# A change to a kernel

A Trainium2 kernel in raw Bass. Each change is traced through the code before it is run; then its result is given, and at the end why.

## The inputs

From the reference program:

~~~python
kernel_name = 'mk_flamingo_gated_d2_seqx_r4_6a84ba'
~~~

The reference program's inputs, by name, type and shape:

~~~text
x: float32 [16, 128, 256]
ctx_1024: float32 [16, 128, 256]
mask_BxSxS2_ff1: float32 [16, 128, 128]
g_xattn: float32 [2]
g_ffn: float32 [2]
L0_xattn_igate_w: float32 [8, 768]
L0_xattn_igate_b: float32 [8]
L0_xattn_fgate_w: float32 [8, 768]
L0_xattn_fgate_b: float32 [8]
L0_xattn_ln_scale: float32 [256]
L0_ffn_router_w: float32 [8, 256]
L0_ffn_expert_bias: float32 [8]
L0_ffn_w1: float32 [8, 512, 256]
L0_ffn_w3: float32 [8, 512, 256]
L0_ffn_w2: float32 [8, 256, 512]
L0_ffn_sw1: float32 [2, 512, 256]
L0_ffn_sw3: float32 [2, 512, 256]
L0_ffn_sw2: float32 [2, 256, 512]
L1_xattn_Wq: float32 [256, 256]
L1_xattn_bq: float32 [256]
L1_xattn_Wk: float32 [256, 256]
L1_xattn_bk: float32 [256]
L1_xattn_Wv: float32 [256, 256]
L1_xattn_bv: float32 [256]
L1_ffn_router_w: float32 [16, 256]
L1_ffn_correction_bias: float32 [16]
L1_ffn_gate_w: float32 [16, 256, 64]
L1_ffn_up_w: float32 [16, 256, 64]
L1_ffn_down_w: float32 [16, 64, 256]
L1_ffn_shared_gate_w: float32 [512, 256]
L1_ffn_shared_up_w: float32 [512, 256]
L1_ffn_shared_down_w: float32 [256, 512]
~~~

## The kernel

This version passes the check below. Parts that the changes do not touch are left out, as marked.

~~~python
from contextlib import ExitStack
import math
import numpy as np
import concourse.bass as bass
from concourse import mybir
F32 = mybir.dt.float32
F32R = mybir.dt.float32r
U32 = mybir.dt.uint32
I32 = mybir.dt.int32
ALU = mybir.AluOpType
ACT = mybir.ActivationFunctionType
AX = mybir.AxisListType
ds = bass.ds
B, S, D = 16, 128, 256
KT = D // 128
T = B * S
CH = 4
NCH = B // CH
NH0, DH0 = 8, 32
NH1, DH1 = 16, 16
HID = 512
HT = HID // 128
# ... lines 23 to 42 left out
def norm_transpose(nc, tag, X, XNT, cst, XN=None, halves=None, beside=None,
                   products=None):
    half = CH // 2
    with ExitStack() as ctx:
        sb = lambda n, s, d=F32: ctx.enter_context(nc.sbuf_tensor(tag + n, s, d))
        sem = lambda n: ctx.enter_context(nc.semaphore(tag + n))
# ... lines 49 to 53 left out
        xn = XN if XN is not None else sb("xn", [128, B, D])
# ... lines 55 to 60 left out
        if beside is not None:
# ... lines 62 to 68 left out
        def _(dve):
            def finish(c):
                dve.wait_ge(std_ready, c + 1)
                dve.reciprocal(rstd[:, c * CH:(c + 1) * CH], std[:, c * CH:(c + 1) * CH])
                dve.drain()
                dve.scalar_tensor_tensor(shift[:, c * CH:(c + 1) * CH], mean_var[:, c * CH:(c + 1) * CH, 0], -1.0,
                                         rstd[:, c * CH:(c + 1) * CH], ALU.mult, ALU.mult).then_inc(rstd_ready, 1)
                for s in range(c * CH, c * CH + half):
                    last = dve.tensor_scalar(xn[:, s, :], X[:, s, :], mean_var[:, s, 0:1], rstd[:, s:s + 1],
                                             ALU.subtract, ALU.mult)
# ... lines 79 to 85 left out
            for c in range(NCH + 1):
                if c < NCH:
                    for s in range(c * CH, (c + 1) * CH):
                        dve.bn_stats(stats[:, s, :], X[:, s, :])
                    dve.drain()
                    for s in range(c * CH, (c + 1) * CH):
# ... lines 92 to 95 left out
                if c >= 2 and halves is not None:
                    low_halves(c - 2)
            if halves is not None:
                low_halves(NCH - 1)
        @block.tensor
        def _(pe):
            if products is not None:
                products.before(pe)
            for c in range(NCH + 1):
                if c < NCH:
# ... lines 106 to 109 left out
                    for k in range(KT):
                        for j in range(CH):
                            last = pe.transpose(turned[c % 2][k][:, j * 128:(j + 1) * 128],
                                                xn[:, c * CH + j, k * 128:(k + 1) * 128], cst[:, C_ID:C_ID + 128])
                    last.then_inc(turned_ready, 1)
                if c >= 1 and products is not None:
# ... lines 116 to 118 left out
        def _(act):
            def normalise(c):
                act.wait_ge(rstd_ready, c + 1)
                for s in range(c * CH + half, (c + 1) * CH):
                    last = act.activation(xn[:, s, :], X[:, s, :], ACT.Identity, bias=shift[:, s:s + 1],
                                          scale=rstd[:, s:s + 1])
                last.then_inc(xn_act, 1)
            def keep(c):
                act.wait_ge(turned_ready, c + 1)
                dst = XNT if halves is None else halves[0]
                for k in range(KT):
                    last = act.copy(dst[:, k, c * 512:(c + 1) * 512], turned[c % 2][k][:])
                last.then_inc(turned_free if halves is None else hi_ready, 1)
            for c in range(NCH + 2):
                if c < NCH:
                    act.wait_ge(var_ready, c + 1)
                    act.activation(std[:, c * CH:(c + 1) * CH], mean_var[:, c * CH:(c + 1) * CH, 1], ACT.Sqrt,
                                   bias=cst[:, C_EPS:C_EPS + 1]).then_inc(std_ready, 1)
                if 1 <= c <= NCH:
# ... lines 138 to 140 left out
class RouterLogits:
# ... lines 142 to 145 left out
    def chunk(self, pe, c):
        E = self.rw.shape[3]
        hi, lo = self.halves
        for s in range(c * CH, (c + 1) * CH):
            at = 2 * s * E
            for k in range(KT):
                tokens = slice(s * 128, (s + 1) * 128)
                pe.matmul(self.logits[:, at:at + 2 * E], hi[:, k, tokens], self.rw[:, :, k, :],
                          start=(s == 0 and k == 0), stop=False, skip_group_check=True)
                pe.matmul(self.logits[:, at:at + E], lo[:, k, tokens], self.rw[:, 0, k, :],
                          start=False, stop=(k == KT - 1), skip_group_check=True)
class GateProducts:
# ... lines 158 to 169 left out
    def products(self, pe, sequences, src, w, first, last):
        for s in sequences:
            for k in range(KT):
                pe.matmul(self.gate_ps[:, s * 16:(s + 1) * 16], src[:, k, s * 128:(s + 1) * 128], w[:, k, :],
                          start=(first and s == 0 and k == 0), stop=(last and k == KT - 1), skip_group_check=True)
# ... lines 175 to 177 left out
    def chunk(self, pe, c):
        self.products(pe, range(c * CH, (c + 1) * CH), self.XNT, self.wg, False, True)
def gates(nc, gate_ps, cst, bg, AT, ET, m_dram):
    with ExitStack() as ctx:
        sb = lambda n, s, d=F32: ctx.enter_context(nc.sbuf_tensor("g_" + n, s, d))
        sem = lambda n: ctx.enter_context(nc.semaphore("g_" + n))
# ... lines 184 to 209 left out
        def _(dve):
            dve.memset(ones[:], 1.0)
            dve.tensor_tensor(gate_tok[:].rearrange("p g s h -> p s g h"),
                              gate_ps[:, 0:256].rearrange("p (s g h) -> p s g h", s=B, g=2),
                              bg[:].rearrange("p (o g h) -> p o g h", o=1, g=2).broadcast_to([128, B, 2, NH0]),
# ... lines 215 to 219 left out
            dve.scalar_tensor_tensor(absf[:], fg, -1.0, fg, ALU.mult, ALU.max)
# ... lines 221 to 224 left out
            dve.tensor_tensor_scan(cs[:], ones[:], logf[:], 0.0, ALU.mult, ALU.add)
# ... lines 226 to 243 left out
def cell(nc, X, XNT, ctxT_all, ctx_dram, m_dram, cst, AT, ET, g_in, g_tanh, lns, ln_tanh,
         slots_blank):
    PAIRS = B // 2
    with ExitStack() as ctx:
        sb = lambda n, s, d=F32: ctx.enter_context(nc.sbuf_tensor("c_" + n, s, d))
        sem = lambda n: ctx.enter_context(nc.semaphore("c_" + n))
        two = lambda f, n, *a: [f(f"{n}{p}", *a) for p in range(2)]
        val = two(sb, "val", [128, CH, NH0, DH0])
# ... lines 252 to 257 left out
        h = sb("h", [128, B, D])
# ... lines 259 to 269 left out
        def wait(eng, counter, value):
            if value > 0:
                eng.wait_ge(counter, value)
        by_bank = lambda a: a.rearrange("p (r q k t) -> p r q k t", r=4, q=2, k=KT)
        @block.sync
        def _(sp):
            for i in range(PAIRS):
                wait(sp, expo_ready, i - 1)
                for q in range(2):
                    sp.dma_start(mrow[i % 2][:, q].rearrange("p k r t -> p (k r t)"),
                                 m_dram.rearrange("(b h) t -> b (h t)", b=B)[2 * i + q:2 * i + q + 1]
                                 .broadcast_to([128, NH0 * 128])).then_inc(m_loaded[i % 2], 16)
                if i < NCH:
                    wait(sp, v_ready, i - 1)
                    sp.dma_start(val[i % 2][:].rearrange("p s h d -> p s (h d)"),
                                 ctx_dram[i * CH:(i + 1) * CH].rearrange("s p d -> p s d")).then_inc(v_loaded[i % 2], 16)
            sp.wait_ge(slots_blank, 16)
        @block.gpsimd
        def _(pool):
            pool.memset(val1[:, :, :, DH0:DH0 + 1], 1.0)
            for c in range(NCH):
                pool.wait_ge(v_loaded[c % 2], 16 * (c // 2 + 1))
                pool.tensor_copy(val1[:, c * CH:(c + 1) * CH, :, 0:DH0].rearrange("p s h d -> p (s h) d"),
# ... lines 293 to 295 left out
        def _(pe):
            def scores(i):
                wait(pe, cmat_ready, i)
                for q in range(2):
                    tokens = slice((2 * i + q) * 128, (2 * i + q + 1) * 128)
                    for k in range(KT):
                        for r in range(4):
                            strip = slice(32 * r, 32 * r + 32)
                            at = r * 512 + (q * KT + k) * 128
                            last = pe.matmul(score[:, at:at + 128], ctxT_all[strip, k, tokens], XNT[strip, k, tokens],
                                             start=True, stop=True, skip_group_check=True)
                last.then_inc(score_ready, 1)
            def values(i):
                pe.wait_ge(cmat_ready, i + 1)
                pe.wait_ge(v_ready, 2 * i // CH + 1)
                wait(pe, h_ready, i - 1)
                for q in range(2):
                    for k in range(KT):
                        for r in range(4):
                            n = 4 * k + r
                            last = pe.matmul(pv[i % 2][:, q * 512 + n * 33:q * 512 + (n + 1) * 33], cmat[i % 2][:, q, k, r],
                                             val1[:, 2 * i + q, n], start=True, stop=True, skip_group_check=True)
# ... lines 318 to 339 left out
        def _(dve):
            def exponents(i):
                dve.wait_ge(m_loaded[i % 2], 32 * (i // 2 + 1))
                wait(dve, dmat_ready, i - 1)
                dve.tensor_tensor(expo[i % 2][:].rearrange("p q k r t -> p (q k r) t"),
                                  mrow[i % 2][:].rearrange("p q k r t -> p (q k r) t"),
                                  cst[:, C_PEN:C_PEN + 128].rearrange("p (o t) -> p o t", o=1).broadcast_to([128, 16, 128]),
                                  ALU.add).then_inc(expo_ready, 1)
            def weights(i):
# ... lines 349 to 351 left out
                for q in range(2):
                    last = dve.tensor_tensor(cmat[i % 2][:, q].rearrange("p k r t -> p r k t"),
                                             by_bank(score[:])[:, :, q],
                                             dmat[i % 2][:, q].rearrange("p k r t -> p r k t"), ALU.mult)
                last.then_inc(cmat_ready, 1)
            def finish(i):
# ... lines 358 to 367 left out
                for q in range(2):
                    last = dve.tensor_tensor(h[:, 2 * i + q, :].rearrange("p (h d) -> p h d", h=NH0), o[:, q, :, 0:DH0],
                                             rden[:, q].rearrange("p (h o) -> p h o", o=1).broadcast_to([128, NH0, DH0]),
                                             ALU.mult)
# ... lines 372 to 376 left out
            dve.tensor_scalar(ln_tanh[:], lns[:], g_tanh[:, 0:1], None, ALU.mult)
# ... lines 378 to 389 left out
            for s in range(B):
                dve.scalar_tensor_tensor(h[:, s, :], h[:, s, :], hmv[:, s, 0:1], ln_tanh[:], ALU.subtract, ALU.mult)
# ... lines 392 to 394 left out
            for s in range(B):
                dve.scalar_tensor_tensor(X[:, s, :], h[:, s, :], hrstd[:, s:s + 1], X[:, s, :], ALU.mult, ALU.add)
def attention(nc, X, XNT, ctxT_dram, mask_dram, w_dram, bq_dram, bv_dram, cst, tanh_col):
    HH = NH1 // 2
    with ExitStack() as ctx:
        sb = lambda n, s, d=F32: ctx.enter_context(nc.sbuf_tensor("a_" + n, s, d))
        sem = lambda n: ctx.enter_context(nc.semaphore("a_" + n))
        pb = lambda n: ctx.enter_context(nc.psum_tensor("a_" + n, [128, 512], F32))
        two = lambda f, n, *a: [f(f"{n}{p}", *a) for p in range(2)]
        w = sb("w", [128, 3, KT, D])
        bqk = sb("bqk", [128, 2, KT])
        bv = sb("bv", [128, D])
# ... lines 407 to 416 left out
        o_sb = sb("o_sb", [128, D])
        proj = pb("proj")
        score = [[pb(f"score{q}{k}") for k in range(2)] for q in range(2)]
        turned = two(pb, "turned")
        out_ps = pb("out_ps")
# ... lines 422 to 429 left out
        def wait(eng, counter, value):
            if not isinstance(value, int) or value > 0:
                eng.wait_ge(counter, value)
        def over(eng, body):
            body(0, 0)
            body(1, 1)
            with eng.Fori(0, (B - 4) // 2) as i:
# ... lines 437 to 440 left out
        tokens = lambda s: ds(s * 128, 128) if not isinstance(s, int) else slice(s * 128, (s + 1) * 128)
        bc = lambda a, n: a.rearrange("p (h o) -> p h o", o=1).broadcast_to([128, a.shape[1], n])
        rep = lambda a, n: a.rearrange("p (o t) -> p o t", o=1).broadcast_to([128, n, a.shape[1]])
        @block.sync
        def _(sp):
            sp.dma_start(w[:], w_dram.rearrange("w p k n -> p w k n")).then_inc(w_loaded, 16)
            sp.dma_start(bqk[:], bq_dram).then_inc(w_loaded, 16)
            sp.dma_start(bv[:], bv_dram.rearrange("(o n) -> o n", o=1).broadcast_to([128, D])).then_inc(w_loaded, 16)
            def load(s, p):
# ... lines 450 to 452 left out
                sp.dma_start(msk[p][:], mask_dram[ds(s, 1)].rearrange("o q k -> (o q) k")).then_inc(m_loaded[p], 16)
            over(sp, load)
        @block.tensor
        def _(pe):
# ... lines 457 to 498 left out
            def body(s, p, nth):
                first, end = isinstance(s, int) and s == 0, isinstance(s, int) and s == B - 1
# ... lines 501 to 503 left out
                if not first:
# ... lines 505 to 508 left out
                if not first:
# ... lines 510 to 514 left out
            with pe.Fori(0, (B - 4) // 2) as i:
# ... lines 516 to 522 left out
        def _(pool):
# ... lines 524 to 526 left out
            def prepare(s, p, nth):
                pool.wait_ge(m_loaded[p], nth * 16)
                wait(pool, score_free, 2 * s - 2)
                pool.tensor_tensor(msk1[p][:], msk[p][:], cst[:, C_ONE:C_ONE + 1].broadcast_to([128, 128]),
                                   ALU.subtract)
                pool.drain()
                pool.tensor_scalar(pen[p][:], msk1[p][:], 10000.0, None, ALU.mult).then_inc(pen_ready, 1)
                pool.wait_ge(qk_ready, s + 1)
                wait(pool, score_ready, 2 * s - 2)
                for q in range(KT):
                    pool.tensor_tensor(kbd[p][:, q], rep(kT[p][:, q], HH), bc(cst[:, C_BD1:C_BD1 + HH], 128),
                                       ALU.mult).then_inc(kbd_ready, 1)
# ... lines 539 to 544 left out
            with pool.Fori(0, (B - 2) // 2) as i:
# ... lines 546 to 586 left out
        def _(dve):
# ... lines 588 to 594 left out
            def soft(s, p, q):
# ... lines 596 to 600 left out
                for g in range(2):
                    last = dve.scalar_tensor_tensor(sc[p][q][:, 4 * g:4 * g + 4], rep(pen[p][:], 4), math.sqrt(DH1),
                                                    score[q][g][:].rearrange("p (h t) -> p h t", h=4),
                                                    ALU.mult, ALU.add)
                last.then_inc(score_free, 1)
                dve.drain()
                red = dve.tensor_reduce(mx[q][:], sc[p][q][:], AX.X, ALU.max)
# ... lines 608 to 612 left out
            def finish(s):
# ... lines 614 to 617 left out
                dve.tensor_scalar(rs2[:], rs[:], tanh_col, None, ALU.mult)
                dve.drain()
                dve.tensor_tensor(o_sb[:].rearrange("p (h d) -> p h d", h=NH1), o[:, :, 0:DH1], bc(rs2[:], DH1),
                                  ALU.mult).then_inc(out_free, 1)
                dve.drain()
                xs = X[:, ds(s, 1), :].rearrange("p o d -> p (o d)")
                dve.tensor_tensor(xs, xs, o_sb[:], ALU.add)
# ... lines 625 to 634 left out
def top1(dve, src, oh, mx, rev, shape):
    bc = lambda a: a.rearrange("p g (k o) -> p g k o", o=1).broadcast_to(shape)
    dve.tensor_reduce(mx, src, AX.X, ALU.max)
# ... lines 638 to 640 left out
    dve.tensor_tensor(oh, oh, rev, ALU.mult)
    dve.drain()
    dve.tensor_reduce(mx, oh, AX.X, ALU.max)
# ... lines 644 to 646 left out
def route0(nc, ps, bias_dram, cst, slots, slot_weight, tile_expert, tanh_col):
    with ExitStack() as ctx:
        sb = lambda n, s, d=F32: ctx.enter_context(nc.sbuf_tensor("r0_" + n, s, d))
        sem = lambda n: ctx.enter_context(nc.semaphore("r0_" + n))
# ... lines 651 to 664 left out
        def _(sp):
            sp.dma_start(eb[:], bias_dram.rearrange("(o n) -> o n", o=1).broadcast_to([128, E0])).then_inc(loaded, 16)
# ... lines 667 to 679 left out
        def _(dve):
            dve.wait_ge(loaded, 16)
            shape = [128, B, 1, E0]
            rev = cst[:, C_REV:C_REV + E0].rearrange("p (a b e) -> p a b e", a=1, b=1).broadcast_to(shape)
# ... lines 684 to 689 left out
            dve.tensor_tensor(lg[:], oh0[:],
                              eb[:].rearrange("p (a b e) -> p a b e", a=1, b=1).broadcast_to(shape), ALU.add)
            dve.drain()
            dve.tensor_reduce(m1[:], lg[:], AX.X, ALU.max)
            top1(dve, lg[:], oh0[:], scratch[:], rev, shape)
            dve.scalar_tensor_tensor(flat(l2), flat(oh0), -BIG, flat(lg), ALU.mult, ALU.add)
            dve.drain()
            dve.tensor_reduce(m2[:], l2[:], AX.X, ALU.max)
# ... lines 698 to 707 left out
            dve.tensor_scalar(slot_weight[:, :, 0:1], m2[:], tanh_col, None, ALU.mult)
            dve.drain()
            dve.tensor_tensor(slot_weight[:, :, 1:2], slot_weight[:, :, 0:1], e2[:], ALU.mult)
            dve.wait_ge(counts_ready, 1)
            cols = lambda a: a[:].rearrange("p e s -> p (e s)")
            dve.tensor_copy(cols(total), count_ps[:, 128:256])
            dve.drain()
            dve.tensor_tensor_scan(cols(running), cst[:, C_KEEP:C_KEEP + 128], cols(total), 0.0, ALU.mult, ALU.add)
            dve.drain()
            dve.tensor_tensor(over[:], running[:, :, B - 1:B].broadcast_to([128, E0, B]),
                              cst[:, C_STEP:C_STEP + B].rearrange("p (o j) -> p o j", o=1).broadcast_to([128, E0, B]),
                              ALU.is_gt)
            dve.drain()
            dve.tensor_reduce(ntile[:], over[:], AX.X, ALU.add)
            dve.drain()
            dve.tensor_tensor_scan(tile_end[:], cst[:, C_ONES:C_ONES + E0], ntile[:], 0.0, ALU.mult, ALU.add)
# ... lines 724 to 727 left out
            dve.scalar_tensor_tensor(running[:], base[:].rearrange("p (e o) -> p e o", o=1).broadcast_to([128, E0, B]),
                                     128.0, running[:], ALU.mult, ALU.add)
            dve.drain()
            dve.tensor_tensor(cols(pos), count_ps[:, 0:128], cols(running), ALU.add)
            dve.drain()
            for k, oh in enumerate((oh0, oh1)):
                dve.tensor_tensor(total[:].rearrange("p e s -> p s e") if k == 0 else over[:].rearrange("p e s -> p s e"),
                                  oh[:].rearrange("p s b e -> p s (b e)"), pos[:].rearrange("p e s -> p s e"), ALU.mult)
            dve.drain()
            for k, part in enumerate((total, over)):
                dve.tensor_reduce(slot_f[:, :, k:k + 1].rearrange("p s k -> p (s k)"), part[:].rearrange("p e s -> p s e"),
                                  AX.X, ALU.add)
            dve.tensor_tensor(ended[:], cst[0:1, C_TILE:C_TILE + NT].rearrange("p (i o) -> p i o", o=1)
                              .broadcast_to([1, NT, E0]),
                              tile_end[0:1, :].rearrange("p (o e) -> p o e", o=1).broadcast_to([1, NT, E0]), ALU.is_ge)
            dve.drain()
            dve.tensor_copy(slots[:], slot_f[:].rearrange("p s k -> p k s"))
            dve.tensor_reduce(expert_f[:], ended[:], AX.X, ALU.add)
# ... lines 746 to 749 left out
def routed_tiles(nc, W, w_dram, first_late, xg_dram, y_dram, tile_expert, cst):
    with ExitStack() as ctx:
        sb = lambda n, s, d=F32: ctx.enter_context(nc.sbuf_tensor("t_" + n, s, d))
        sem = lambda n: ctx.enter_context(nc.semaphore("t_" + n))
        pb = lambda n: ctx.enter_context(nc.psum_tensor("t_" + n, [128, 512], F32))
        two = lambda f, n, *a: [f(f"{n}{p}", *a) for p in range(2)]
        x = two(sb, "x", [128, D + 1])
        next_dest, dest = two(sb, "next_dest", [128, 1], I32), two(sb, "dest", [128, 1], I32)
        xT = two(sb, "xT", [128, KT, 128])
        act_g = two(sb, "act_g", [128, HID])
        hid = two(sb, "hid", [128, HID])
        hidT = two(sb, "hidT", [128, HT, 128])
        y = two(sb, "y", [128, D])
        gate, up, y_ps = two(pb, "gate"), two(pb, "up"), two(pb, "y_ps")
        x_turned, h_turned = pb("x_turned"), pb("h_turned")
# ... lines 765 to 767 left out
        silu_ready, hid_ready, ht_ready, hidT_ready = sem("silu_ready"), sem("hid_ready"), sem("ht_ready"), sem("hidT_ready")
# ... lines 769 to 771 left out
        def wait(eng, counter, value):
            if not isinstance(value, int) or value > 0:
                eng.wait_ge(counter, value)
        def over(eng, body):
# ... lines 776 to 778 left out
            with eng.Fori(0, pairs) as j:
# ... lines 780 to 785 left out
        def _(sp):
            def load(i, p, nth):
                wait(sp, xt_ready, i - 1)
                wait(sp, dest_ready, i - 1)
                sp.dma_start(x[p][:], xg_dram[ds(i * 128, 128), :]).then_inc(x_loaded[p], 16)
# ... lines 791 to 805 left out
        def _(pe):
# ... lines 807 to 813 left out
            def product(i, p, out, part, ready, e):
                if part == 0:
                    pe.wait_ge(xT_ready, i + 1)
                wait(pe, hid_ready, i - 1)
                for k in range(KT):
                    at = (part * KT + k) * HID
                    last = pe.matmul(out[p][:], xT[p][:, k], W[:, ds(e, 1), at:at + HID],
                                     start=(k == 0), stop=(k == KT - 1))
                last.then_inc(ready, 1)
            def turn_hidden(i, p):
                pe.wait_ge(hid_ready, i + 1)
                wait(pe, hidT_ready, i)
                for h in range(HT):
                    last = pe.transpose(h_turned[:, h * 128:(h + 1) * 128], hid[p][:, h * 128:(h + 1) * 128],
                                        cst[:, C_ID:C_ID + 128])
                last.then_inc(ht_ready, 1)
            def down(i, p, e):
                pe.wait_ge(hidT_ready, i + 1)
                wait(pe, y_ready, i - 1)
                for h in range(HT):
                    at = 2 * KT * HID + h * D
                    last = pe.matmul(y_ps[p][:, 0:D], hidT[p][:, h], W[:, ds(e, 1), at:at + D],
                                     start=(h == 0), stop=(h == HT - 1))
                last.then_inc(down_ready, 1)
            expert = lambda i: pe.value_load(tile_expert[0:1, ds(i, 1)], min_val=0, max_val=E0 - 1)
            def body(i, p, nth):
                e = expert(i)
                if inside(i, NT - 1):
                    e_next = expert(i + 1)
                    product(i + 1, 1 - p, gate, 0, gate_ready, e_next)
                turn_hidden(i, p)
                if inside(i, NT - 1):
                    product(i + 1, 1 - p, up, 1, up_ready, e_next)
# ... lines 847 to 852 left out
            product(0, 0, gate, 0, gate_ready, e0)
            product(0, 0, up, 1, up_ready, e0)
# ... lines 855 to 857 left out
        def _(act):
            def body(i, p, nth):
                act.wait_ge(gate_ready, i + 1)
                wait(act, hid_ready, i - 1)
                act.activation(act_g[p][:], gate[p][:], ACT.Silu).then_inc(silu_ready, 1)
# ... lines 863 to 867 left out
        def _(dve):
            def keep_x(i, p):
                dve.wait_ge(xt_ready, i + 1)
                wait(dve, up_ready, i - 1)
                dve.tensor_copy(xT[p][:].rearrange("p k t -> p (k t)"), x_turned[:, 0:D]).then_inc(xT_ready, 1)
                dve.tensor_copy(next_dest[p][:], x[p][:, D:D + 1].bitcast(I32)).then_inc(dest_ready, 1)
            def body(i, p, nth):
                dve.wait_ge(silu_ready, i + 1)
                dve.wait_ge(up_ready, i + 1)
                wait(dve, ht_ready, i - 1)
                dve.tensor_tensor(hid[p][:], act_g[p][:], up[p][:], ALU.mult).then_inc(hid_ready, 1)
# ... lines 879 to 884 left out
                dve.tensor_scalar(y[p][:], y_ps[p][:, 0:D], 1.0, None, ALU.mult)
# ... lines 886 to 890 left out
def combine(nc, X, y_dram, slot_weight):
    with ExitStack() as ctx:
        picked = ctx.enter_context(nc.sbuf_tensor("m_picked", [128, 2, B, D], F32))
        loaded = [[ctx.enter_context(nc.semaphore(f"m_loaded{c}{k}")) for k in range(2)] for c in range(NCH)]
        block = ctx.enter_context(nc.Block())
        @block.sync
        def _(sp):
            rows = y_dram[0:2 * T, :].rearrange("(k s p) d -> p k s d", k=2, s=B)
            for c in range(NCH):
                for k in range(2):
                    part = slice(c * CH, (c + 1) * CH)
                    sp.dma_start(picked[:, k, part, :], rows[:, k, part, :]).then_inc(loaded[c][k], 16)
        @block.vector
        def _(dve):
            for c in range(NCH):
                for k in range(2):
                    dve.wait_ge(loaded[c][k], 16)
                    for s in range(c * CH, (c + 1) * CH):
                        dve.scalar_tensor_tensor(X[:, s, :], picked[:, k, s, :], slot_weight[:, s, k:k + 1],
                                                 X[:, s, :], ALU.mult, ALU.add)
                    dve.drain()
def route1(nc, ps, beside, bias_dram, cst, comb_dram):
    with ExitStack() as ctx:
        sb = lambda n, s, d=F32: ctx.enter_context(nc.sbuf_tensor("r1_" + n, s, d))
        sem = lambda n: ctx.enter_context(nc.semaphore("r1_" + n))
# ... lines 916 to 929 left out
        def _(sp):
            sp.dma_start(eb[:], bias_dram.rearrange("(o n) -> o n", o=1).broadcast_to([128, E1])).then_inc(loaded, 16)
# ... lines 932 to 952 left out
        def _(dve):
# ... lines 954 to 963 left out
            rev = lambda n, sh: cst[:, C_REV:C_REV + n].rearrange("p (a b e) -> p a b e", a=1, b=1).broadcast_to(sh)
            dve.tensor_tensor(sbias[:], sg[:], eb[:].rearrange("p (o e) -> p o e", o=1).broadcast_to([128, B, E1]),
                              ALU.add)
            dve.drain()
            dve.tensor_reduce(g1[:], in_groups(sbias), AX.X, ALU.max)
            top1(dve, in_groups(sbias), in_groups(oh), gtmp[:], rev(EPG, gshape), gshape)
            dve.scalar_tensor_tensor(flat(cur), flat(oh), -BIG, flat(sbias), ALU.mult, ALU.add)
            dve.drain()
            dve.tensor_reduce(g2[:], in_groups(cur), AX.X, ALU.max)
# ... lines 973 to 976 left out
            dve.scalar_tensor_tensor(flat(gs), flat(gsel), -BIG, flat(gs), ALU.mult, ALU.add)
# ... lines 978 to 981 left out
            dve.tensor_scalar(gs[:], gsel[:], 1.0, BIG, ALU.subtract, ALU.mult)
            dve.drain()
            dve.tensor_tensor(in_groups(cur), in_groups(sbias),
                              gs[:].rearrange("p s (g o) -> p s g o", o=1).broadcast_to(gshape), ALU.add)
            dve.drain()
            for s in range(B):
                dve.max(largest[:, s, :], cur[:, s, :])
            dve.drain()
            dve.memset(largest[:, :, 4:8], -BIG)
            dve.drain()
            for s in range(B):
                dve.match_replace(oh[:, s, :], largest[:, s, :], cur[:, s, :], BIG)
            dve.drain()
            dve.scalar_tensor_tensor(in_groups(sel), in_groups(oh), BIG,
                                     gsel[:].rearrange("p s (g o) -> p s g o", o=1).broadcast_to(gshape),
                                     ALU.is_equal, ALU.mult)
            dve.drain()
            dve.tensor_tensor(sel[:], sel[:], sg[:], ALU.mult)
            dve.drain()
            dve.tensor_reduce(one[:], whole(sel), AX.X, ALU.add)
            dve.drain()
            dve.tensor_scalar(one2[:], one[:], 1e-20, None, ALU.add)
            dve.drain()
            dve.reciprocal(one[:], one2[:])
            dve.drain()
            dve.tensor_tensor(comb[:].rearrange("p e s -> p s e"), sel[:], one[:].broadcast_to([128, B, E1]),
                              ALU.mult).then_inc(comb_ready, 1)
            dve.wait_ge(turned_ready, 1)
            dve.tensor_copy(combT[:].rearrange("p x t -> p (x t)"), ps2[:, 0:256]).then_inc(combT_ready, 1)
class Split:
    def __init__(self, ctx, nc, tag, one):
        self.one = one
        self.jobs = []
        self.loaded = [ctx.enter_context(nc.semaphore(f"{tag}_loaded{p}")) for p in range(3)]
        self.done = ctx.enter_context(nc.semaphore(tag + "_done"))
    def add(self, src, raw, hi, lo, slot, nth, after):
        self.jobs.append((src, raw, hi, lo, slot, nth, after))
    def part(self, jobs):
        return SplitPart(self, jobs)
class SplitPart:
    def __init__(self, split, jobs):
        self.split, self.jobs = split, jobs
    def sync(self, sp):
        for n in self.jobs:
            src, raw, hi, lo, slot, nth, after = self.split.jobs[n]
            if after:
                sp.wait_ge(self.split.done, after)
            sp.dma_start(raw, src).then_inc(self.split.loaded[slot], 16)
    def pool(self, pool):
        for n in self.jobs:
            src, raw, hi, lo, slot, nth, after = self.split.jobs[n]
            pool.wait_ge(self.split.loaded[slot], 16 * nth)
            pool.tensor_tensor(hi, raw, self.split.one.broadcast_to([128, raw.shape[1]]), ALU.mult)
            pool.drain()
            pool.tensor_tensor(lo, raw, hi.bitcast(F32), ALU.subtract).then_inc(self.split.done, 1)
class BesideShared:
    def __init__(self, ctx, nc, XN, W, w_dram, first_late, under_tokens, xg_dram, slots, home, slots_blank):
        self.home, self.slots_blank = home, slots_blank
        self.XN, self.W, self.w_dram, self.first_late, self.under_tokens = XN, W, w_dram, first_late, under_tokens
        self.xg_dram, self.slots = xg_dram, slots
        self.scattered = ctx.enter_context(nc.semaphore("e_scattered"))
        self.w_loaded = ctx.enter_context(nc.semaphore("e_w_loaded"))
    def pool(self, pool):
        pool.wait_ge(self.slots_blank, 16)
        for k in range(2):
            if k > 0:
                pool.wait_ge(self.scattered, 16 * k * B)
            pool.tensor_copy(self.XN[:, :, D:D + 1].bitcast(I32), self.home[:, k, :].rearrange("p (s o) -> p s o", o=1))
            pool.drain()
            for s in range(B):
                pool.indirect_dma_start(self.xg_dram, bass.IndirectOffsetOnAxis(ap=self.slots[:, k, s:s + 1], axis=0),
                                        self.XN[:, s, :], None).then_inc(self.scattered, 16)
        pool.wait_ge(self.scattered, 16 * 2 * B)
    def sync(self, sp):
        for e in range(self.under_tokens, self.first_late):
            sp.dma_start(self.W[:, e, :], self.w_dram[NSH0 + e]).then_inc(self.w_loaded, 16)
        sp.wait_ge(self.scattered, 16 * 2 * B)
        for e in range(self.under_tokens):
            sp.dma_start(self.W[:, e, :], self.w_dram[NSH0 + e]).then_inc(self.w_loaded, 16)
        sp.wait_ge(self.w_loaded, 16 * self.first_late)
# ... lines 1062 to 1082 stand in the diff
        if comb_dram is not None:
            cb_loaded, cb_used = [sem(f"cb_loaded{p}") for p in range(2)], [sem(f"cb_used{p}") for p in range(2)]
        block = ctx.enter_context(nc.Block())
        gate_cols = lambda k, ht: slice(k * HID + ht * 128, k * HID + (ht + 1) * 128)
# ... lines 1087 to 1106 stand in the diff
        if extra is not None:
            @block.gpsimd
            def _(pool):
                extra.pool(pool)
        @block.tensor
        def _(pe):
            pe.sem_inc(h_used, 2)
            def gate_up(c, n):
                b, ht, q = n // HT, n % HT, n % 2
                pe.wait_ge(gu_free, c * U + n + 1)
# ... lines 1117 to 1124 stand in the diff
                if n == 0:
# ... lines 1126 to 1135 stand in the diff
            def pair(c):
                units = [(par, n) for par in range(2) for n in range(U)]
                gate_up(c, 0)
                for (par, n), (last_par, last_n) in zip(units[1:], units):
                    gate_up(c + par, n)
                    down(c + last_par, last_par, last_n)
                down(c + 1, 1, U - 1)
            over_pairs(pe, pair)
        @block.scalar
        def _(act):
            def pair(c):
                for par in range(2):
                    for n in range(U):
# ... lines 1149 to 1155 stand in the diff
            over_pairs(act, pair)
        @block.vector
        def _(dve):
            dve.sem_inc(gu_free, 2)
            dve.sem_inc(y_free, 2)
            if comb_dram is not None:
                for p in range(2):
                    dve.sem_inc(cb_used[p], 1)
            def unit(c, n):
                b, ht, q = n // HT, n % HT, n % 2
# ... lines 1166 to 1190 stand in the diff
                for n in range(U):
                    unit(c, n)
                for n in range(U):
                    unit(c + 1, n)
                    if n == 1:
                        finish(c, 0)
                finish(c + 1, 1)
            over_pairs(dve, pair)
def program(nc, x, ctx_in, ctxT, mask, consts, token_homes, slot_homes, g_xattn, g_ffn, wg, bg_i, bg_f, ln_scale, rw0, eb0, w0,
            wqkv, bqk, bv, rw1, eb1, w1, out):
    m_dram = nc.dram_tensor("m_rows", (128, 128), F32, kind="Internal").ap()
    xg_dram = nc.dram_tensor("slot_tokens", (NT * 128, D + 1), F32, kind="Internal").ap()
    y_dram = nc.dram_tensor("outputs", (2 * T + NT * 128, D), F32, kind="Internal").ap()
    comb_dram = nc.dram_tensor("comb_rows", (E1, T), F32, kind="Internal").ap()
    with ExitStack() as ctx:
        sb = lambda n, s, d=F32: ctx.enter_context(nc.sbuf_tensor(n, s, d))
        X = sb("X", [128, B, D])
        cst = sb("cst", [128, C_END])
        g_in = sb("g_in", [128, 4])
        g_tanh = sb("g_tanh", [128, 4])
        lns = sb("lns", [128, D])
        ln_tanh = sb("ln_tanh", [128, D])
        home = sb("home", [128, 2, B], I32)
        flat = lambda a: a.rearrange("p k e -> p (k e)")
        slots_blank = ctx.enter_context(nc.semaphore("p_slots_blank"))
        home_loaded = ctx.enter_context(nc.semaphore("p_home_loaded"))
        ctx0 = ctx.enter_context(ExitStack())
        sb0 = lambda n, s, d=F32: ctx0.enter_context(nc.sbuf_tensor(n, s, d))
        XNT, AT, ET = sb0("XNT0", [128, KT, T]), sb0("AT", [128, 128]), sb0("ET", [128, 128])
        ctxT_all, wg_sb, bg_sb = sb0("ctxT_all", [128, KT, T]), sb0("wg_sb", [128, 3 * KT, 16]), sb0("bg_sb", [128, 16])
        blank, slot_home = sb0("blank", [128, NT, D + 1]), sb0("slot_home", [128, NT], I32)
        blank_ready = ctx0.enter_context(nc.semaphore("p_blank_ready"))
        gates_loaded = ctx0.enter_context(nc.semaphore("p_gates_loaded"))
        with nc.semaphore("p_loaded") as loaded, nc.Block() as block:
            @block.gpsimd
            def _(pool):
                pool.memset(blank[:], 0.0)
                pool.wait_ge(home_loaded, 16)
                pool.drain()
                pool.tensor_copy(blank[:, :, D:D + 1].bitcast(I32), slot_home[:].rearrange("p (i o) -> p i o", o=1)
                                 ).then_inc(blank_ready, 1)
            @block.sync
            def _(sp):
                sp.dma_start(X[:], x.rearrange("b p d -> p b d")).then_inc(loaded, 16)
                sp.dma_start(cst[:], consts).then_inc(loaded, 16)
                row = lambda a, n: a.rearrange("(o n) -> o n", o=1).broadcast_to([128, n])
                sp.dma_start(g_in[:, 0:2], row(g_xattn, 2)).then_inc(loaded, 16)
                sp.dma_start(g_in[:, 2:4], row(g_ffn, 2)).then_inc(loaded, 16)
                sp.dma_start(lns[:], row(ln_scale, D)).then_inc(loaded, 16)
                sp.dma_start(wg_sb[:], wg).then_inc(gates_loaded, 16)
                sp.dma_start(bg_sb[:, 0:8], row(bg_i, 8)).then_inc(gates_loaded, 16)
                sp.dma_start(bg_sb[:, 8:16], row(bg_f, 8)).then_inc(gates_loaded, 16)
                sp.dma_start(ctxT_all[:], ctxT).then_inc(gates_loaded, 16)
                sp.dma_start(home[:], token_homes).then_inc(loaded, 16)
                sp.dma_start(slot_home[:], slot_homes).then_inc(home_loaded, 16)
                sp.wait_ge(loaded, 96)
        with nc.psum_tensor("gates", [128, 512], F32) as gate_ps:
            beside = GateProducts(ctx0, nc, gate_ps, XNT, ctxT_all, wg_sb, gates_loaded,
                                  blank, blank_ready, xg_dram, slots_blank)
            norm_transpose(nc, "n0_", X, XNT, cst, beside=beside, products=beside)
            gates(nc, gate_ps, cst, bg_sb, AT[:], ET[:], m_dram)
        cell(nc, X, XNT, ctxT_all, ctx_in, m_dram, cst, AT, ET, g_in, g_tanh, lns, ln_tanh, slots_blank)
        ctx0.close()
        with ExitStack() as ctx1:
            W = ctx1.enter_context(nc.sbuf_tensor("W", [128, E0, WN], F32))
            slots = ctx1.enter_context(nc.sbuf_tensor("slots", [128, 2, B], U32))
            slot_weight = ctx1.enter_context(nc.sbuf_tensor("slot_weight", [128, B, 2], F32))
            tile_expert = ctx1.enter_context(nc.sbuf_tensor("tile_expert", [1, NT], I32))
            under_tokens, first_late = 2, E0 - 1
            raw = [W[:, first_late - 1 - p, :] for p in range(2)]
            head = W[:, 0:under_tokens, :].rearrange("p e n -> p (e n)")
            XN = head[:, 0:B * (D + 1)].rearrange("p (s d) -> p s d", s=B)
            with ExitStack() as ctx2:
                half_of = lambda n, s: [ctx2.enter_context(nc.sbuf_tensor(f"{n}{h}", s, F32R)) for h in ("hi", "lo")]
                halves = half_of("x0", [128, KT, T])
                shared = [half_of(f"sw{b}", [128, WN]) for b in range(NSH0)]
                rw_raw = ctx2.enter_context(nc.sbuf_tensor("rw0_raw", [128, KT * E0], F32))
                rw = ctx2.enter_context(nc.sbuf_tensor("rw0_halves", [128, 2, KT, E0], F32R))
                split = Split(ctx2, nc, "s0", cst[:, C_ONE:C_ONE + 1])
                split.add(rw0.rearrange("p k e -> p (k e)"), rw_raw[:], flat(rw[:, 0]), flat(rw[:, 1]), 2, 1, 0)
# ... lines 1271 to 1274 left out
                norm_transpose(nc, "n1_", X, None, cst, XN[:, :, 0:D], halves, split.part([0, 1, 2]),
# ... lines 1276 to 1279 left out
                feed_forward(nc, "f0_", X, halves, [w[0] for w in shared], [w[1] for w in shared], g_tanh[:, 2:3],
                             None, W[:, first_late, :], extra=beside)
            routed_tiles(nc, W, w0, first_late, xg_dram, y_dram, tile_expert, cst)
            combine(nc, X, y_dram, slot_weight)
        with nc.sbuf_tensor("XNT1", [128, KT, T], F32) as XNT:
            norm_transpose(nc, "n2_", X, XNT, cst)
            attention(nc, X, XNT, ctxT, mask, wqkv, bqk, bv, cst, g_tanh[:, 1:2])
        with ExitStack() as ctx2:
# ... lines 1288 to 1290 left out
            raw = ctx2.enter_context(nc.sbuf_tensor("raw1", [128, 2, WN], F32))
# ... lines 1292 to 1298 left out
            with nc.psum_tensor("logits1", [128, 512], F32) as logits:
                norm_transpose(nc, "n3_", X, None, cst, None, halves, split.part([0, 1, 2]),
                               RouterLogits(logits, halves, rw, split.done))
                route1(nc, logits, split.part([3]), eb1, cst, comb_dram)
            feed_forward(nc, "f1_", X, halves, [w[0] for w in blocks], [w[1] for w in blocks], g_tanh[:, 3:4],
                         comb_dram, raw[:].rearrange("p r n -> p (r n)"))
        with nc.semaphore("stored") as stored, nc.Block() as block:
            @block.sync
            def _(sp):
                sp.dma_start(out.rearrange("b p d -> p b d"), X[:]).then_inc(stored, 16)
# ... lines 1309 to 1326 left out
def kernel(**inputs):
# ... lines 1328 to 1332 left out
    def rows(m):
        return m.reshape(-1, 128, m.shape[-1]).transpose(1, 0, 2)
    def ffn_block(gate, up, down):
        return _np.concatenate([rows(m).reshape(128, -1) for m in (gate, up, down)], axis=1)
# ... lines 1337 to 1341 left out
    for b in range(NB1 - 1):
        e = slice(b * EPB, (b + 1) * EPB)
        w1.append(ffn_block(a["L1_ffn_gate_w"][e].transpose(1, 0, 2).reshape(D, HID),
                            a["L1_ffn_up_w"][e].transpose(1, 0, 2).reshape(D, HID),
                            a["L1_ffn_down_w"][e].reshape(HID, D)))
    wqkv = _np.stack([rows(a["L1_xattn_" + n].T) for n in ("Wq", "Wk", "Wv")])
    bqk = _np.stack([a["L1_xattn_" + n].reshape(KT, 128).T for n in ("bq", "bk")], axis=1)
    feeds = [
        ("x", a["x"]), ("ctx_in", ctx_in), ("ctxT", rows(ctx_in.reshape(T, D).T)), ("mask", a["mask_BxSxS2_ff1"]),
# ... lines 1351 to 1353 left out
        ("g_xattn", a["g_xattn"]), ("g_ffn", a["g_ffn"]), ("wg", rows(gate_w.T)),
        ("bg_i", a["L0_xattn_igate_b"]), ("bg_f", a["L0_xattn_fgate_b"]), ("ln_scale", a["L0_xattn_ln_scale"]),
        ("rw0", rows(a["L0_ffn_router_w"].T)), ("eb0", a["L0_ffn_expert_bias"]), ("w0", _np.stack(w0)),
        ("wqkv", wqkv), ("bqk", bqk), ("bv", a["L1_xattn_bv"]),
        ("rw1", rows(a["L1_ffn_router_w"].T)), ("eb1", a["L1_ffn_correction_bias"]), ("w1", _np.stack(w1)),
# ... lines 1359 to 1365 left out
    args.append(nc.dram_tensor("out_0_dram", (B, S, D), _mybir.dt.float32, kind="ExternalOutput").ap())
# ... lines 1367 to 1369 left out
~~~

## The check

Each version is built for the chip and then run in the instruction-level simulator with its race detector on. The run must end, and the outputs must be finite and agree with the reference within bounds. A version can fail by a data race, a semaphore race, a deadlock, NaN or inf, wrong values, a read of memory that it has not written, or a refusal by the build. The simulator fills memory that was never written with NaN and refuses most reads of bytes that still belong to an earlier tile. The race detector takes semaphore waits and drains, with what follows from them, as order. Queue order serves between TensorE's matmuls and transposes, except in the row-tile case below; on another engine it does not order a compute instruction's write after an earlier compute instruction's read, whatever the distance. It also counts as data races, when nothing orders them, two engines on one PSUM bank and 32-partition quadrant, reads included; two matmuls from different row tiles of one tiling mode into one bank and quadrant; and two Pool instructions in which different Q7 cores both read or both write the same 16 partitions, the cores being counted from each operand's start partition. A wait on an engine's compute instruction covers its earlier compute instructions. Most reads of SBUF or PSUM bytes last written under another tensor's name are refused, padding included.

## Change 1, to the kernel above

~~~diff
--- before.py
+++ after.py
@@ -1062,21 +1062,24 @@
 def feed_forward(nc, tag, X, halves, whi, wlo, tanh_col, comb_dram, plain, extra=None):
     nblocks = len(whi)
     U = nblocks * HT
-    UR = U - HT
+    FS = 2
+    FT = FS * 128
+    NF = B // FS
     with ExitStack() as ctx:
         sb = lambda n, s, d=F32: ctx.enter_context(nc.sbuf_tensor(tag + n, s, d))
         sem = lambda n: ctx.enter_context(nc.semaphore(tag + n))
         pb = lambda n: ctx.enter_context(nc.psum_tensor(tag + n, [128, 512], F32))
         xhi, xlo = halves
-        act_g = [plain[:, p * 512:(p + 1) * 512] for p in range(2)]
-        hid = [plain[:, (2 + p) * 512:(3 + p) * 512] for p in range(2)]
-        hhi = [sb(f"hhi{p}", [128, 512], F32R) for p in range(2)]
-        hlo = [sb(f"hlo{p}", [128, 512], F32R) for p in range(2)]
+        act_g = [plain[:, p * FT:(p + 1) * FT] for p in range(2)]
+        hid = [plain[:, (2 + p) * FT:(3 + p) * FT] for p in range(2)]
+        hhi = [sb(f"hhi{p}", [128, FT], F32R) for p in range(2)]
+        hlo = [sb(f"hlo{p}", [128, FT], F32R) for p in range(2)]
         if comb_dram is not None:
-            cb = [plain[:, 2048 * (1 + p):2048 * (2 + p)].rearrange("p (h t) -> p h t", h=HT) for p in range(2)]
-        gate = [pb(f"gate{p}") for p in range(2)]
-        up = [pb(f"up{p}") for p in range(2)]
-        y = [[pb(f"y{p}{j}") for j in range(2)] for p in range(2)]
+            cb = [plain[:, 2048 + HT * FT * p:2048 + HT * FT * (p + 1)].rearrange("p (h t) -> p h t", h=HT) for p in range(2)]
+        gate_up_ps = [pb(f"gate_up{p}") for p in range(2)]
+        gate = [b[:, 0:FT] for b in gate_up_ps]
+        up = [b[:, FT:2 * FT] for b in gate_up_ps]
+        y = [pb(f"y{p}") for p in range(2)]
         gu_ready, gu_free, silu_ready = sem("gu_ready"), sem("gu_free"), sem("silu_ready")
         hid_ready, hhi_ready, hlo_ready = sem("hid_ready"), sem("hhi_ready"), sem("hlo_ready")
         h_used, y_free = sem("h_used"), sem("y_free")
@@ -1087,20 +1090,20 @@
         up_cols = lambda k, ht: slice((KT + k) * HID + ht * 128, (KT + k) * HID + (ht + 1) * 128)
         down_cols = lambda ht: slice(2 * KT * HID + ht * D, 2 * KT * HID + (ht + 1) * D)
         def over_pairs(eng, body):
-            with eng.Fori(0, NCH // 2) as i:
+            with eng.Fori(0, NF // 2) as i:
                 body(i * 2)
         if comb_dram is not None or extra is not None:
             @block.sync
             def _(sp):
                 if comb_dram is not None:
-                    with sp.Fori(0, NCH) as c:
+                    with sp.Fori(0, NF) as c:
                         for b in range(1, nblocks):
                             slot = b - 1
                             sp.wait_ge(cb_used[slot], c + 1)
                             for h in range(EPB // HT):
                                 rows = comb_dram.rearrange("(b ht two) t -> b ht two t", b=nblocks - 1, two=2)[
-                                    slot:slot + 1, :, h, ds(c * 512, 512)]
-                                sp.dma_start(cb[slot][64 * h:64 * h + 64], rows.broadcast_to([64, HT, 512])
+                                    slot:slot + 1, :, h, ds(c * FT, FT)]
+                                sp.dma_start(cb[slot][64 * h:64 * h + 64], rows.broadcast_to([64, HT, FT])
                                              ).then_inc(cb_loaded[slot], 16)
                 if extra is not None:
                     extra.sync(sp)
@@ -1117,8 +1120,9 @@
                 for out, cols in ((gate, gate_cols), (up, up_cols)):
                     passes = [(w, x, k) for k in range(KT) for w, x in ((whi, xhi), (whi, xlo), (wlo, xhi))]
                     for m, (w, x, k) in enumerate(passes):
-                        last = pe.matmul(out[q][:], w[b][:, cols(k, ht)], x[:, k, ds(c * 512, 512)],
-                                         start=(m == 0), stop=(m == len(passes) - 1))
+                        last = pe.matmul(out[q], w[b][:, cols(k, ht)], x[:, k, ds(c * FT, FT)],
+                                         start=(m == 0 and out is gate), stop=(m == len(passes) - 1),
+                                         skip_group_check=True)
                 last.then_inc(gu_ready, 1)
             def down(c, par, n):
                 b, ht, q = n // HT, n % HT, n % 2
@@ -1126,10 +1130,10 @@
                     pe.wait_ge(y_free, c + 1)
                 for part, h, ready in ((0, hhi, hhi_ready), (1, hlo, hlo_ready)):
                     pe.wait_ge(ready, c * U + n + 1)
-                    for j in range(CH):
+                    for j in range(FS):
                         for w in ((whi, wlo) if part == 0 else (whi,)):
-                            first = n == 0 and part == 0 and w is whi and j % 2 == 0
-                            last = pe.matmul(y[par][j // 2][:, (j % 2) * D:(j % 2 + 1) * D],
+                            first = n == 0 and part == 0 and w is whi and j == 0
+                            last = pe.matmul(y[par][:, j * D:(j + 1) * D],
                                              h[q][:, j * 128:(j + 1) * 128], w[b][:, down_cols(ht)],
                                              start=first, stop=(n == U - 1 and part == 1), skip_group_check=True)
                 last.then_inc(h_used, 1)
@@ -1149,7 +1153,7 @@
                         q = n % 2
                         u = (c + par) * U + n
                         act.wait_ge(gu_ready, u + 1)
-                        act.activation(act_g[q], gate[q][:], ACT.Silu).then_inc(silu_ready, 1)
+                        act.activation(act_g[q], gate[q], ACT.Silu).then_inc(silu_ready, 1)
                         act.wait_ge(hid_ready, u + 1)
                         act.wait_ge(h_used, u + 1)
                         act.copy(hhi[q][:], hid[q]).then_inc(hhi_ready, 1)
@@ -1166,25 +1170,24 @@
                 u = c * U + n
                 if comb_dram is None or b == 0:
                     dve.wait_ge(silu_ready, u + 1)
-                    dve.tensor_tensor(hid[q], act_g[q], up[q][:], ALU.mult).then_inc(gu_free, 1)
+                    dve.tensor_tensor(hid[q], act_g[q], up[q], ALU.mult).then_inc(gu_free, 1)
                 else:
-                    dve.wait_ge(gu_ready, u + 1)
+                    dve.wait_ge(silu_ready, u + 1)
                     if ht == 0:
                         dve.wait_ge(cb_loaded[b - 1], c * 32 + 32)
-                    last = dve.tensor_tensor(hid[q], up[q][:], cb[b - 1][:, ht], ALU.mult)
+                    last = dve.tensor_tensor(hid[q], up[q], cb[b - 1][:, ht], ALU.mult)
                     if ht == HT - 1:
                         last.then_inc(cb_used[b - 1], 1)
                     dve.drain()
-                    dve.wait_ge(silu_ready, u + 1)
                     dve.tensor_tensor(hid[q], hid[q], act_g[q], ALU.mult).then_inc(gu_free, 1)
                 dve.drain().then_inc(hid_ready, 1)
                 dve.wait_ge(hhi_ready, u + 1)
                 dve.tensor_tensor(hlo[q][:], hid[q], hhi[q][:].bitcast(F32), ALU.subtract).then_inc(hlo_ready, 1)
             def finish(c, par):
                 dve.wait_ge(h_used, (c + 1) * U + 2)
-                for j in range(CH):
-                    xs = X[:, ds(c * CH + j, 1), :].rearrange("p o d -> p (o d)")
-                    last = dve.scalar_tensor_tensor(xs, y[par][j // 2][:, (j % 2) * D:(j % 2 + 1) * D], tanh_col, xs,
+                for j in range(FS):
+                    xs = X[:, ds(c * FS + j, 1), :].rearrange("p o d -> p (o d)")
+                    last = dve.scalar_tensor_tensor(xs, y[par][:, j * D:(j + 1) * D], tanh_col, xs,
                                                     ALU.mult, ALU.add)
                 last.then_inc(y_free, 1)
             def pair(c):
~~~

### Trace

1. The hunks, in order.
- Hunk 1: `UR` is removed and `FS = 2`, `FT = 256`, `NF = 8` are added. `act_g`, `hid`, `hhi`, `hlo` become 256 wide. `cb[p]` becomes `plain[:, 2048+1024p : 3072+1024p]`. `gate[p]` and `up[p]` become the two halves of one bank `gate_up{p}`. `y` becomes two banks instead of four.
- Hunk 2: the pair loop runs `NF // 2 = 4` trips. The sync loop runs 8 trips and loads `cb` 256 tokens wide (`cb_used`, `cb_loaded`).
- Hunk 3: the gate and up matmuls take N = 256, `start` only on the first gate matmul, and `skip_group_check=True`.
- Hunk 4: `down` loops over 2 sequences into `y[par]`, with `first` at `j == 0`.
- Hunk 5: Silu reads the slice `gate[q]`.
- Hunk 6: the routed branch waits on `silu_ready` in place of `gu_ready` before reading `up[q]`, and the later wait is dropped. `finish` indexes `c * FS + j`.

2. Is the removed name `UR` still used? Lines 1062 to 1197 are all printed, in the kernel or in the diff, and none names `UR` apart from its definition. It was local to `feed_forward`, so nothing breaks.

3. Layout of `plain`. `act_g` covers columns 0–511, `hid` 512–1023 and `cb` 2048–4095. These are disjoint and lie inside the old ranges (0–2047 and 2048–6143). PSUM use falls from 8 banks to 4, and SBUF use shrinks. Each matmul output is 256 fp32 and stays inside one bank: `up` occupies bytes 1024–2047.

4. Written-bits in the shared bank. The Trainium skill, page "PSUM — Partial Sum Buffer", states that a first matmul clears the bits of the whole bank on the quadrants it writes, and that a matmul without the flag overwrites where the bit is clear and adds where it is set.
- For unit u, gate m=0 has `start=True` and M = 128, so all four quadrants of the bank are cleared. It writes columns 0–255, and m=1..5 add there.
- Up m=0 has `start=False`. Columns 256–511 have clear bits, so it overwrites the stale sums of unit u−2, and m=1..5 add.
- No second start falls inside the unit, so both sums are right. This is the idiom that page gives for groups on disjoint columns, and its warning about two starts in one bank does not apply.

5. Can ScalarE and VectorE meet on `gate_up{q}`? ScalarE reads `gate[q]` in `act.activation(act_g[q], gate[q], ACT.Silu).then_inc(silu_ready, 1)`.
- The plain branch reads `up[q]` after `dve.wait_ge(silu_ready, u + 1)`.
- The routed branch used to read `up[q]` after `gu_ready` only, which would now collide. The change puts `dve.wait_ge(silu_ready, u + 1)` first.
- `silu_ready` is raised once per unit by the Silu itself, so value u+1 means Silu u is complete. That Silu followed `act.wait_ge(gu_ready, u + 1)`, so all twelve matmuls are covered as well.
- ScalarE's next read of bank q is Silu u+2, behind `gu_ready ≥ u+3`, which comes after step 6's wait.

6. Can TensorE write bank q while it is still read? `pe.wait_ge(gu_free, c * U + n + 1)` has the preset `sem_inc(gu_free, 2)`.
- Units 0 and 1 pass at once. Unit 2 needs 3, which is the increment from unit 0. Unit u needs the increment from unit u−2, which has the same q because U is a multiple of 4.
- In the plain branch that increment sits on the instruction that reads `up[q]`. In the routed branch it sits on the later `tensor_tensor(hid[q], hid[q], act_g[q])`, after a drain.
- Both follow `silu_ready ≥ u−1`, so ScalarE's read of the gate half is also finished. The bank passes PE → ACT → DVE → PE with a wait at each handover.

7. The dropped second wait. The second `tensor_tensor` reads `act_g[q]`, and the `silu_ready` wait now stands earlier on the same queue with the same value, so it still holds. The overwrite of `act_g[q]` by Silu u+2 follows `gu_ready ≥ u+3`, which follows `gu_free` from unit u, the instruction that reads it. The write of `hid[q]` in unit u follows the wait on `hhi_ready` in unit u−2, which covers ScalarE's copy. It also follows the drain of unit u−1, which covers VectorE's read for `hlo`.

8. Could the earlier wait deadlock? ScalarE issues Silu u after the copy of unit u−1, which needs `hid_ready ≥ u` and `h_used ≥ u`.
- `hid_ready ≥ u` comes from VectorE's unit u−1, which lies before the new wait.
- `h_used ≥ u` has preset 2 and needs `down` of unit u−3, which needs `hlo_ready` of that unit, also earlier.
- `cb_used` now rises after Silu u. The sync queue uses it only for the load of chunk c+1, which is needed U units later. No cycle forms.

9. The `cb` loads. `EPB` is defined in left-out lines. The unchanged `c * 32 + 32` agrees with two DMAs of 16 per slot per chunk, and the rearrange has `two=2`.
- At c=0, `cb_used ≥ 1` holds by the preset, and VectorE waits for 32.
- At c=3, the sync queue needs 4, which is three releases, and VectorE waits for 128.
- At c=7, the sync queue needs 8, VectorE waits for 256, and tokens 1792–2047 end at T = 2048.
- The loads of chunk c+1 are issued only after the release at `ht == HT - 1` of chunk c, which follows VectorE's wait. No later increment can fill an earlier count.
- Source `[64, 4, 256]` matches `cb[slot][64h:64h+64]`, where 1024 columns split with h=4 give t = 256.

10. `down` and `y`. In each chunk the first matmul (n=0, part 0, j=0, `whi`) has `start` and clears bank `y[par]`. The j=1 `whi` matmul overwrites columns 256–511, and all later matmuls add. `h[q][:, j*128:(j+1)*128]` reaches column 255 of 256.
- `pe.wait_ge(y_free, c + 1)` has preset 2. Chunk 2 needs 3, which is `finish(0)`. Chunk 7 needs 8, which is `finish(5)`, the same parity.
- `finish(c)` waits for `h_used ≥ (c+1)U + 2`, the last `down` of chunk c. At c=7 that is 8U+2, the total reached.
- `finish(c, 0)` reads `y[0]` while TensorE writes `y[1]`, a different bank.

11. Coverage. The pair loop gives c = 0, 2, 4, 6 and c+1, so chunks 0–7. `ds(c * FT, FT)` covers tokens 256c to 256c+255, which are sequences 2c and 2c+1. `finish` updates `X` at `c * FS + j`, the same two sequences, ending at 15. All three engines use `over_pairs`, so each counts 8U units. The number of blocks in layer 1 is set in left-out lines, and every count of units above scales with U.

12. New names. `gate_up{p}` is fully written by twelve matmuls before its first read. `y{p}` columns 0–511 are written before `finish` reads them. The narrower `hhi` and `hlo` are written whole by the copy and the subtract. Each VectorE instruction still has at most one PSUM tensor input. The arithmetic per token is unchanged, with the same three passes in the same order.

13. Weighing. No step found a fault. The riskiest new access is VectorE's read of `up[q]` in the routed branch, now in the same bank as ScalarE's read of `gate[q]`. It is closed by the moved `dve.wait_ge(silu_ready, u + 1)`. The next risk is the up group opening without `start`, which is closed by the bank-wide clear from gate m=0. The version is expected to pass.

Verdict before the run: it passes the check (chance of passing: 90 in 100).

### Result

The version passed the check. It also gave the right result on a Trainium2 chip.

## Why change 1 passed

A near version failed with a data race:

~~~text
PsumBankConflict: PSUM bank conflict (core 0): DVE READ(f1_gate_up0) and the earlier Activation READ(f1_gate_up0) both use PSUM bank 0, partitions 0-31, and nothing orders them: the earlier instruction is Activation instruction #590 and engine DVE is only synchronized with Activation instructions through #589.
Prior Instruction I-5678 : ACT Activation wait:S[f1_gu_ready]>=R[Activation_tmp_5675] out=[dt.float32@raw1_set:[[6144, 128], [1, 256]]] in=[dt.float32@f1_gate_up0_set:[[512, 128], [1, 256]], 0, 1, 0] func=ActivationFunctionType.Silu  update:S[f1_silu_ready]++1
[cut]
~~~

From that version to this one:

~~~diff
--- before.py
+++ after.py
@@ -1173,5 +1173,5 @@
                     dve.tensor_tensor(hid[q], act_g[q], up[q], ALU.mult).then_inc(gu_free, 1)
                 else:
-                    dve.wait_ge(gu_ready, u + 1)
+                    dve.wait_ge(silu_ready, u + 1)
                     if ht == 0:
                         dve.wait_ge(cb_loaded[b - 1], c * 32 + 32)
@@ -1180,5 +1180,4 @@
                         last.then_inc(cb_used[b - 1], 1)
                     dve.drain()
-                    dve.wait_ge(silu_ready, u + 1)
                     dve.tensor_tensor(hid[q], hid[q], act_g[q], ALU.mult).then_inc(gu_free, 1)
                 dve.drain().then_inc(hid_ready, 1)
~~~

The change packs `gate[q]` and `up[q]` into one bank, `gate_up{p}`, which ScalarE and VectorE both read. The Trainium skill, page "PSUM — Partial Sum Buffer", states that two engines on one bank and quadrant collide, even for two reads of disjoint columns; the check counts this as a race.

The weak place is the routed branch of `unit`. In the passing kernel `tensor_tensor(hid[q], up[q][:], cb[b - 1][:, ht], ...)` ran after `gu_ready` alone, beside the Silu, protected by `up` having a bank of its own. The near version kept that wait with the shared bank. Its message shows "DVE READ(f1_gate_up0)" unordered against the Silu I-5678, which also waits only on `f1_gu_ready`. The message is cut before the VectorE instruction, but the routed multiply is the only VectorE read of that bank with no `silu_ready` wait before it. The `f1_` tag fits, since `f0_` has no `comb_dram`. Message and page agree.

Here `dve.wait_ge(silu_ready, u + 1)` stands before that read and replaces the later wait. Only the Silu raises `silu_ready`, once per unit, so the Silu and the 12 matmuls before it are complete. `pe.wait_ge(gu_free, c * U + n + 1)` keeps TensorE out until both readers finish.

`start=(m == 0 and out is gate)` clears the bank's bits once, so the first up matmul overwrites. The right result on the chip bears this out. The near version on a chip: not run.

The trace in hindsight. Step 5 decided it: it saw that the routed read of `up[q]` after `gu_ready` alone would collide in the shared bank, which is the near version's fault, and closed it with the moved `silu_ready` wait. No step's conclusion is found false. Step 8's "U units later" is loose: from the release at `ht == HT - 1` to the next chunk's wait at `ht == 0` of the same block there are U − 3 units, which changes nothing. Step 9 rested on left-out lines for `EPB` and took two DMAs per slot and chunk from `c * 32 + 32`. Step 11 rested on left-out lines for the block count of layer 1. The pass bears out the two DMAs; it does not show the block count, which step 11 did not need. The chip result settles the second risk of step 13, the up group opening without `start`.

To carry over. When a change packs two PSUM tensors into one bank, list every engine that reads or writes either half, in every branch, and check that a wait orders each pair, since reads of disjoint columns by two engines also collide. Check as well that no matmul issued into the shared bank carries `start` while another group there is still accumulating.
